# A change to a kernel

A Trainium2 kernel in raw Bass. Each change is traced through the code before it is run; then its result is given, and at the end why.

## The inputs

From the reference program:

~~~python
kernel_name = 'mk_flamingo_gated_d1_seqx_r4_f5d648'
~~~

The reference program's inputs, by name, type and shape:

~~~text
x: float32 [4, 512, 256]
ctx_2048: float32 [4, 512, 512]
g_xattn: float32 [1]
g_ffn: float32 [1]
L0_xattn_w_qkv: float32 [768, 256]
L0_xattn_w_proj: float32 [256, 256]
L0_xattn_b_proj: float32 [256]
L0_ffn_router_w: float32 [256, 8]
L0_ffn_w1: float32 [8, 256, 1024]
L0_ffn_w2: float32 [8, 1024, 256]
L0_ffn_bias: float32 [1, 1, 256]
~~~

## The kernel

This version passes the check below. Parts that the changes do not touch are left out, as marked.

~~~python
from contextlib import ExitStack
import concourse.bass as bass
from concourse import mybir
ALU = mybir.AluOpType
ACT = mybir.ActivationFunctionType
F32 = mybir.dt.float32
F32R = mybir.dt.float32r
BF16 = mybir.dt.bfloat16
U32 = mybir.dt.uint32
I32 = mybir.dt.int32
AX_X = mybir.AxisListType.X
P = 128
B, T, C = 4, 512, 256
H, D = 16, 16
TC = 512
NKEY = TC + T
KT = NKEY // P
QT = T // P
G, HG = 4, 4
NGROUP = B * G
E, F, TOPK = 8, 1024, 2
NTOK = B * T
CAP = NTOK // E
SLOTS = TOPK * CAP
NSLOT = E * SLOTS
ROW = C + TOPK + 1
NPART = 3
PAIRS = [(0, 0), (0, 1), (0, 2), (1, 0), (1, 1), (2, 0)]
KROWS = len(PAIRS) * D
AROWS = KROWS + NPART
EPS = 1e-5
ROOT_SEED = 1597463007.0
NEWTON = 3
NORM_LINKS = 6 + 3 * NEWTON
NOBODY = 1 << 20
DROPPED = 1 << 16
SLOTS_PER_GROUP = 16
STEPS = NGROUP * SLOTS_PER_GROUP
PERIOD = G * SLOTS_PER_GROUP
LEAD = 24
TURN = PERIOD - LEAD
NP = 4
def steps_at(c):
    s, p, g = c % SLOTS_PER_GROUP, c % PERIOD, c // SLOTS_PER_GROUP
    behind = 1 <= g <= NGROUP
    if behind and s == 1:
        yield "copy_out", g - 1
    if c < STEPS:
        yield "scores", c
    if 2 <= c <= STEPS and s % 2 == 0:
        yield "values", (s // 2 - 1) % KT
    if s % 2 and c + LEAD < STEPS:
        yield "max", c + LEAD - 1
        yield "max", c + LEAD
    if behind and s == 1 and g + 3 < NGROUP:
        yield "load", g + 3
    if s == 2 and g >= 3 and g + 1 < NGROUP:
        yield "set_v", g + 1
    if behind and s == 5:
        yield "turn_out", g - 1
    if s == 10 and g + 1 < NGROUP:
        yield "turn_max", g + 1
    for name in ROUTE_AT.get(p, []) if c >= PERIOD else []:
        yield name, c // PERIOD - 1
ROUTE_AT = {7: ["attn_t0"], 8: ["attn_t1"], 12: ["proj0"], 14: ["proj1"], 15: ["norm2"],
            23: ["x1_t0"], 24: ["x1_t1"], 29: ["router"], 31: ["top2"], 34: ["ranks"], 37: ["scatter"]}
SHARED = ("turn_out", "turn_max", "attn_t0", "attn_t1", "proj0", "proj1", "x1_t0", "x1_t1", "router",
          "ranks")
TURNS = 2 * G + 8
class Tally:
    def __init__(self):
        self.n, self.reg, self.per = 0, None, 0
    def step(self, m=1):
        self.n += m
    def at(self, d=0):
        return self.n + d if self.reg is None else self.reg * self.per + (self.n + d)
    def begin(self, reg, per):
        self.reg, self.per, self.n0 = reg, per, self.n
    def end(self, turns):
        assert self.n - self.n0 == self.per, (self.n - self.n0, self.per)
        self.n, self.reg = self.n0 + self.per * turns, None
def build(nc, x_in, ctx_kT, ctx_v, g_x, g_f, w_qkvT, w_projT, b_proj, router_w, w1, w2, bias, out):
    stack = ExitStack()
    phase1 = ExitStack()
    phase2 = ExitStack()
    def sb(name, shape, dt, where=stack):
        return where.enter_context(nc.sbuf_tensor(name, shape, dt))
    def sem(name):
        return stack.enter_context(nc.semaphore(name))
    with stack:
# ... lines 91 to 99 left out
        bias_row = sb("bias_row", [P, C], F32)
        x_sb = sb("x_sb", [P, B * QT, C], F32)
        w1_raw = [sb("w1_raw0", [P, 2, F], F32)]
        w2_raw = [sb("w2_raw0", [P, F // P, C], F32)]
        stats = sb("stats", [P, QT, 6], F32)
        meanvar = sb("meanvar", [P, QT, 2], F32)
        rstd = sb("rstd", [P, QT], F32)
        var = sb("var", [P, QT], F32)
        held_p = sb("held_p", [P, 10], F32)
        held = sb("held", [P, 2], F32)
        root_t = sb("root_t", [P, QT], F32)
        v_stash = sb("v_stash", [P, 2, B, QT, C], F32, phase1)
        v_ones = sb("v_ones", [P, KT, H, 2 * D], F32, phase1)
        q6 = sb("q6", [P, H, T], BF16, phase1)
        k6 = sb("k6", [P, H, NKEY], BF16, phase1)
        o_t = sb("o_t", [P, T], F32, phase1)
        o_nat = sb("o_nat", [P, QT, C], F32, phase1)
        o_natT = sb("o_natT", [P, 2, T], F32, phase1)
        w_p = sb("w_p", [P, 2, C], F32, phase1)
        w_r = sb("w_r", [P, 2, E], F32, phase1)
        xd = sb("xd", [P, QT, ROW], F32, phase1)
        x1T = sb("x1T", [P, 2, T], F32, phase1)
        rden = sb("rden", [P, QT, HG], F32, phase1)
# ... lines 123 to 142 left out
        empty = sb("empty", [P, ROW], F32, phase1)
        with ExitStack() as early:
            xn = sb("xn", [P, QT, C], F32, early)
            xnT = sb("xnT", [P, 2, T], F32, early)
            w_qkv = sb("w_qkv", [P, 2, 3 * C], F32, early)
            qk = sb("qk", [P, 4, T], F32, early)
            ctxk = sb("ctxk", [P, 2, T], F32, early)
        pexp = [sb(f"pexp{i}", [P, HG, T], F32, phase1) for i in range(NP)]
        phase1.close()
        w1_raw.append(sb("w1_raw1", [P, 2, F], F32, phase2))
        w2_raw.append(sb("w2_raw1", [P, F // P, C], F32, phase2))
        xe = [sb(f"xe{i}", [P, SLOTS // P, ROW], F32, phase2) for i in range(2)]
        tok_u = [sb(f"tok_u{i}", [P, SLOTS // P], U32, phase2) for i in range(2)]
        xeT = [sb(f"xeT_{h}", [P, 2, SLOTS], F32R, phase2) for h in ("hi", "lo")]
        w1_p = [[sb(f"w1_{h}{i}", [P, 2, F], F32R, phase2) for h in ("hi", "lo")] for i in range(2)]
        w2_p = [[sb(f"w2_{h}{i}", [P, F // P, C], F32R, phase2) for h in ("hi", "lo")] for i in range(2)]
        hid = sb("hid", [P, 4, SLOTS], F32, phase2)
        hid_p = [sb(f"hid_{h}", [P, F // P, SLOTS], F32R, phase2) for h in ("hi", "lo")]
        y_sb = [sb(f"y_sb{i}", [P, SLOTS // P, C], F32, phase2) for i in range(2)]
        phase2.close()
        ps = stack.enter_context(nc.psum_tensor("ps", [P, 8, 512], F32))
        q_dram = nc.dram_tensor("q_parts", (B, NPART, C, T), BF16, kind="Internal").ap()
        k_dram = nc.dram_tensor("k_parts", (B, NPART, C, NKEY), BF16, kind="Internal").ap()
        slot_dram = nc.dram_tensor("slot_rows", (NSLOT, ROW), F32, kind="Internal").ap()
# ... lines 167 to 180 left out
        st_ready, exp_done = sem("scores_ready"), sem("exp_done")
        pv_done, o_copied = sem("pv_done"), sem("o_copied")
        v_set = sem("v_set")
        misc_ready, misc_free = sem("misc_ready"), sem("misc_free")
        shift_done = sem("shift_parts_done")
        x1_done, xd_done = sem("x1_done"), sem("xd_done")
        lexp_done, hot_done, slot_done = sem("lexp_done"), sem("hot_done"), sem("slot_done")
        res_done, res_out, scattered = sem("residual_done"), sem("residual_stored"), sem("scattered")
        w_raw_in = [sem(f"w_raw_in{i}") for i in range(2)]
        xe_in = [sem(f"xe_in{i}") for i in range(2)]
        xeT_ready, xeT_done = sem("xeT_ready"), sem("xeT_done")
        w_cut = sem("w_cut")
        h_ready, h_out, hid_done = sem("h_ready"), sem("h_out"), sem("hid_done")
        hhi_done, y_ready, y_done = sem("hhi_done"), sem("y_ready"), sem("y_done")
        tok_done, added, rows_added = sem("tok_done"), sem("added"), sem("rows_added")
        xd_free = sem("xd_free")
        def bank(i, n=1):
            return ps[:, i, :] if n == 1 else ps[:, i:i + n, :]
        MISC = bank(7)
        SPE = SLOTS // P
        FT = F // P
        def run_steps(eng, steps, tallies, turn=TURN):
            steps(0, turn)
            with eng.Fori(0, B - 1) as i:
                for t, per in tallies:
                    t.begin(i, per)
                steps(turn, turn + PERIOD, i)
                for t, per in tallies:
                    t.end(B - 1)
            steps(turn + PERIOD * (B - 1), STEPS + PERIOD)
        block = stack.enter_context(nc.Block())
        @block.sync
        def _(sp):
            sp.sem_inc(parts_out, 6 * 16)
            sp.dma_start(gates[:, 0:1], g_x.broadcast_to([P, 1])).then_inc(gate_in, 16)
            sp.dma_start(gates[:, 1:2], g_f.broadcast_to([P, 1])).then_inc(gate_in, 16)
            sp.dma_start(x_sb[:, :, :], x_in.rearrange("(t p) c -> p t c", p=P)).then_inc(x_in_s, 16)
            sp.dma_start(w_qkv[:, :, :], w_qkvT.rearrange("(k p) n -> p k n", p=P)).then_inc(w_in, 16)
            sp.dma_start(b_row[:, :], b_proj.broadcast_to([P, C])).then_inc(consts_in, 16)
            sp.dma_start(bias_row[:, :], bias.broadcast_to([P, C])).then_inc(consts_in, 16)
            sp.dma_start(w_p[:, :, :], w_projT.rearrange("(k p) n -> p k n", p=P)).then_inc(consts_in, 16)
            sp.dma_start(w_r[:, :, :], router_w.rearrange("(k p) n -> p k n", p=P)).then_inc(consts_in, 16)
# ... lines 223 to 227 left out
            with sp.Fori(0, B) as b:
# ... lines 229 to 236 left out
                for i in range(NPART):
                    sp.dma_start(q_dram[bass.ds(b, 1), i].rearrange("a (m p) t -> p (a m) t", p=P),
                                 parts[:, i, 0:2, :]).then_inc(parts_out, 16)
                    sp.dma_start(k_dram[bass.ds(b, 1), i, :, TC:NKEY].rearrange("a (m p) t -> p (a m) t", p=P),
                                 parts[:, i, 2:4, :]).then_inc(parts_out, 16)
            def load_weights(e, k):
                sp.dma_start(w1_raw[k][:, :, :], w1[bass.ds(e, 1)].rearrange("a (k p) f -> p (a k) f", p=P)) \
                    .then_inc(w_raw_in[k], 16)
                sp.dma_start(w2_raw[k][:, :, :], w2[bass.ds(e, 1)].rearrange("a (k p) c -> p (a k) c", p=P)) \
                    .then_inc(w_raw_in[k], 16)
            def load_rows(e, k):
                sp.dma_start(xe[k][:, :, :], slot_dram[bass.ds(e * SLOTS, SLOTS), :]
                             .rearrange("(s p) c -> p s c", p=P)).then_inc(xe_in[k], 16)
            def load_group(b, g):
                for r, (pq, pk) in enumerate(PAIRS):
                    sp.dma_start(q6[r * D:(r + 1) * D, HG * g:HG * (g + 1), :],
                                 q_dram[bass.ds(b, 1), pq, HG * D * g:HG * D * (g + 1), :]
                                 .rearrange("a (h d) t -> d (a h) t", d=D)).then_inc(qk_in[g], 16)
                    sp.dma_start(k6[r * D:(r + 1) * D, HG * g:HG * (g + 1), :],
                                 k_dram[bass.ds(b, 1), pk, HG * D * g:HG * D * (g + 1), :]
                                 .rearrange("a (h d) t -> d (a h) t", d=D)).then_inc(qk_in[g], 16)
# ... lines 258 to 267 left out
            def shift_rows(g):
                shifts.step()
                sp.wait_ge(shift_done, shifts.at())
                for i in range(NPART):
                    sp.dma_start(q6[KROWS + i:KROWS + i + 1, HG * g:HG * (g + 1), :]
                                 .rearrange("o h (q t) -> o (h q) t", t=P),
                                 neg_parts[:, i, :]).then_inc(shift_in[g], 16)
            def steps(c0, c1, i=0):
                for c in range(c0, c1):
                    for what, n in steps_at(c):
                        if what == "scores":
                            st.step(2)
                        elif what == "load":
                            sp.wait_ge(st_ready, st.at(-4))
                            load_group(i + n // G, n % G)
                        elif what == "turn_max":
                            shift_rows(n % G)
            shift_rows(0)
            run_steps(sp, steps, [(st, 2 * PERIOD), (shifts, G)], turn=2)
            sp.wait_ge(pv_done, NGROUP * KT)
            sp.wait_ge(scattered, B * QT * TOPK * 16)
            sp.wait_ge(res_out, B * 16)
            load_rows(0, 0)
            load_weights(1, 1)
            load_rows(1, 1)
            def reload(n, k):
                sp.wait_ge(w_cut, n + 1)
                load_weights(n + 2, k)
                sp.wait_ge(y_done, (n + 1) * SPE + 2)
                load_rows(n + 2, k)
            with sp.Fori(0, (E - 2) // 2) as j:
                reload(j * 2, 0)
                reload(j * 2 + 1, 1)
            sp.wait_ge(added, E * SPE * 16)
        @block.gpsimd
        def _(pool):
            link_n = Tally()
            def link(ins):
                ins.then_inc(chain_p, 1)
                link_n.step()
                pool.wait_ge(chain_p, link_n.at())
            def touch(k):
                return pool.tensor_tensor(held_p[:, k:k + 1], held_p[:, 9:10], held_p[:, 9:10], ALU.mult)
            def hold(k):
                touch(k).then_inc(chain_p, 1)
                link_n.step()
            def copy(dst, src):
                names = {2: "p (a) -> p a", 3: "p (a b) -> p a b", 4: "p (a b c) -> p a b c"}[len(src.shape)]
                units = {k: 1 for k in "abc"[:len(src.shape) - 2]}
                one = held_p[0:src.shape[0], 9:10].rearrange(names, **units)
                return pool.tensor_tensor(dst, src, one.to_broadcast(list(src.shape)), ALU.mult)
            def spread(row, n):
                return row[:, :].rearrange("p (o c) -> p o c", o=1).to_broadcast([P, n, C])
            pool.sem_inc(cparts_done, 1)
# ... lines 322 to 338 left out
            link(pool.memset(empty[:, :], 0.0))
            pool.memset(empty[:, C + TOPK:ROW], float(NOBODY)).then_inc(empty_done, 1)
            def batch(b):
                pool.wait_ge(ctxk_in, (b + 1) * 16)
                pool.wait_ge(cparts_out, (b + 1) * (3 * 16))
                link(copy(c_parts[:, 0], ctxk[:, :, :]))
                link(pool.tensor_tensor(ctxk[:, :, :], ctxk[:, :, :], c_parts[:, 0], ALU.subtract))
                link(copy(c_parts[:, 1], ctxk[:, :, :]))
                pool.tensor_tensor(c_parts[:, 2], ctxk[:, :, :], c_parts[:, 1], ALU.subtract) \
                    .then_inc(cparts_done, 1)
# ... lines 349 to 357 left out
            def set_v(b, g):
                for half in range(2):
                    ins = copy(
                        v_ones[:, half * QT:(half + 1) * QT, HG * g:HG * (g + 1), 0:D],
                        v_stash[:, half, bass.ds(b, 1), :, HG * D * g:HG * D * (g + 1)]
                        .rearrange("p o t (h d) -> p (o t) h d", d=D))
                ins.then_inc(v_set, 1)
            for g in range(G):
                set_v(0, g)
            def cut_max():
                pool.wait_ge(misc_free, turn.at())
                link(copy(neg_parts[:, 0, :], neg_m[:, :]))
                link(pool.tensor_tensor(neg_m[:, :], neg_m[:, :], neg_parts[:, 0, :], ALU.subtract))
                link(copy(neg_parts[:, 1, :], neg_m[:, :]))
                pool.tensor_tensor(neg_parts[:, 2, :], neg_m[:, :], neg_parts[:, 1, :], ALU.subtract) \
                    .then_inc(shift_done, 1)
            turn.step()
            cut_max()
            pool.wait_ge(gates_done, 1)
            pool.wait_ge(consts_in, 4 * 16)
            pool.tensor_scalar(bias_row[:, :], bias_row[:, :], tanh_g[:, 1:2], None, ALU.mult)
            link(pool.tensor_scalar(b_row[:, :], b_row[:, :], tanh_g[:, 0:1], None, ALU.mult))
            pool.wait_ge(xn_done, B)
            pool.tensor_tensor(x_sb[:, :, :], x_sb[:, :, :], spread(b_row, B * QT), ALU.add).then_inc(xb_done, 1)
            def steps(c0, c1, i=0):
                for c in range(c0, c1):
                    for what, n in steps_at(c):
                        if what in SHARED:
                            turn.step()
                        if what == "values":
                            pv.step()
                        elif what == "set_v":
                            pool.wait_ge(pv_done, pv.at(-1 - 2 * KT))
                            set_v(i + n // G, n % G)
                        elif what == "turn_max":
                            pool.wait_ge(shift_in[(n - 1) % G], (i + ((n - 1) // G + 1)) * (16 * NPART))
                            cut_max()
                        elif what == "scatter":
                            rt.step()
                            pool.wait_ge(xd_done, rt.at())
                            rows = x_sb[:, bass.ds(i * QT + n * QT, QT), :]
                            pool.tensor_tensor(rows, rows, spread(bias_row, QT), ALU.add).then_inc(res_done, 1)
                            pool.wait_ge(empty_out, 16)
                            pool.wait_ge(slot_done, rt.at())
                            hold(0)
                            for t in range(QT):
                                for k in range(TOPK):
                                    pool.indirect_dma_start(
                                        out=slot_dram, out_offset=bass.IndirectOffsetOnAxis(
                                            ap=slot_u[:, t, k:k + 1], axis=0),
                                        in_=xd[:, t, :], in_offset=None,
                                        bounds_check=NSLOT - 1, oob_is_err=False).then_inc(scattered, 16)
                            pool.wait_ge(res_done, rt.at())
                            hold(1)
                            pool.dma_start(out[bass.ds(i * T + n * T, T), :].rearrange("(q p) c -> p q c", p=P),
                                           rows).then_inc(res_out, 16)
                            pool.wait_ge(scattered, rt.at() * (QT * TOPK * 16))
                            touch(2).then_inc(xd_free, 1)
            run_steps(pool, steps, [(pv, G * KT), (turn, TURNS), (rt, 1), (link_n, 3 * G + 2)])
            def add_rows(n, k):
                pool.wait_ge(tok_done, n + 1)
                link(touch(8))
                for s in range(SPE):
                    pool.wait_ge(y_done, n * SPE + (s + 3))
                    hold(3 + s)
                    pool.indirect_dma_start(
                        out=out, out_offset=bass.IndirectOffsetOnAxis(ap=tok_u[k][:, s:s + 1], axis=0),
                        in_=y_sb[k][:, s, :], in_offset=None, bounds_check=NTOK - 1, oob_is_err=False,
                        compute_op=ALU.add).then_inc(added, 16)
                pool.wait_ge(added, n * (SPE * 16) + SPE * 16)
                touch(7).then_inc(rows_added, 1)
            pool.wait_ge(res_out, B * 16)
            with pool.Fori(0, E // 2) as j:
                link_n.begin(j, 2 * (SPE + 1))
                add_rows(j * 2, 0)
                add_rows(j * 2 + 1, 1)
                link_n.end(E // 2)
        @block.scalar
        def _(act):
            act.sem_inc(qkv_out, 6)
            act.sem_inc(xnT_done, 2)
            act.sem_inc(h_out, 4)
            act.wait_ge(gate_in, 32)
            act.activation(tanh_g[:, :], gates[:, :], ACT.Tanh).then_inc(gates_done, 1)
            with act.Fori(0, B) as b:
                for k in range(2):
                    act.wait_ge(xnT_ready, b * 2 + (k + 1))
                    act.activation(xnT[:, k, :], bank(k), ACT.Copy).then_inc(xnT_done, 1)
                act.wait_ge(parts_done, b + 1)
                for m in range(4):
# ... lines 448 to 450 left out
                for j in range(2):
                    act.wait_ge(qkv_ready, b * 6 + (5 + j))
                    act.activation(v_stash[:, 1, bass.ds(b, 1), 2 * j:2 * j + 2, :].rearrange("p o t c -> p (o t c)"),
                                   bank(6 + j), ACT.Copy).then_inc(qkv_out, 1)
            st, kt_n, turn, oc, rt, tmax = (Tally() for _ in range(6))
            def evict(dst, scale=1.0, src=MISC):
                turn.step()
                act.wait_ge(misc_ready, turn.at())
                return act.activation(dst, src, ACT.Copy, scale=scale).then_inc(misc_free, 1)
            def turn_max():
                tmax.step()
                evict(neg_m[:, :], -1.0, MISC[0:SLOTS_PER_GROUP, 0:P])
            def steps(c0, c1, i=0):
                for c in range(c0, c1):
                    for what, n in steps_at(c):
                        if what == "scores":
                            kt, pair = c % SLOTS_PER_GROUP // 2, c % 2
                            buf = pexp[kt % NP]
                            if pair == 0:
                                kt_n.step()
                                if c >= 2 * NP:
                                    act.wait_ge(pv_done, kt_n.at(-NP))
                            for j in range(2):
                                st.step()
                                act.wait_ge(st_ready, st.at())
                                act.activation(buf[:, 2 * pair + j, :], bank(4 + j), ACT.Exp).then_inc(exp_done, 1)
                        elif what == "copy_out":
                            oc.step()
                            act.wait_ge(pv_done, oc.at() * KT)
                            act.wait_ge(misc_ready, turn.at())
                            act.activation(o_t[:, :], bank(6), ACT.Copy).then_inc(o_copied, 1)
                        elif what == "turn_max":
                            act.wait_ge(shift_done, tmax.at())
                            turn_max()
                        elif what in ("attn_t0", "attn_t1"):
                            evict(o_natT[:, int(what[-1]), :])
                        elif what in ("x1_t0", "x1_t1"):
                            evict(x1T[:, int(what[-1]), :])
                        elif what in SHARED:
                            turn.step()
                        elif what == "top2":
                            rt.step()
                            act.wait_ge(misc_free, turn.at())
                            act.activation(lexp[:, :, :], lshift[:, :, :], ACT.Exp).then_inc(lexp_done, 1)
            turn_max()
            act.wait_ge(parts_done, B + 1)
            act.wait_ge(cparts_done, B + 1)
            run_steps(act, steps, [(st, 2 * PERIOD), (kt_n, G * KT), (turn, TURNS), (oc, G), (rt, 1), (tmax, G)])
            with act.Fori(0, E) as e:
                for f in range(FT):
                    act.wait_ge(h_ready, e * FT + (f + 1))
                    act.wait_ge(hid_done, e * FT + (f + 1))
                    act.activation(hid[:, f % 4, :], bank(2 + f % 4), ACT.Gelu_apprx_tanh).then_inc(h_out, 1)
                    act.wait_ge(h_out, e * FT + (f + 5))
                    act.activation(hid_p[0][:, f, :], hid[:, f % 4, :], ACT.Copy).then_inc(hhi_done, 1)
        @block.vector
        def _(dve):
            link_n = Tally()
            def link(ins):
                ins.then_inc(chain_v, 1)
                link_n.step()
                dve.wait_ge(chain_v, link_n.at())
            def hold():
                dve.tensor_copy(held[:, 0:1], held[:, 1:2]).then_inc(chain_v, 1)
                link_n.step()
            def x_row(b, t):
                return x_sb[:, bass.ds(b * QT + t, 1), :].rearrange("p o c -> p (o c)")
            def layer_norm(dst, b, done):
# ... lines 519 to 535 left out
                for t in range(QT):
                    ins = dve.tensor_scalar(dst[:, t, 0:C], x_row(b, t), meanvar[:, t, 0:1],
                                            rstd[:, t:t + 1], ALU.subtract, ALU.mult)
                ins.then_inc(done, 1)
            def cut(b):
                dve.wait_ge(qkv_out, b * 6 + 10)
                dve.wait_ge(parts_out, (b + 1) * (6 * 16))
                link(dve.tensor_copy(parts[:, 0], qk[:, :, :]))
                link(dve.tensor_tensor(qk[:, :, :], qk[:, :, :], parts[:, 0], ALU.subtract))
                link(dve.tensor_copy(parts[:, 1], qk[:, :, :]))
                dve.tensor_tensor(parts[:, 2], qk[:, :, :], parts[:, 1], ALU.subtract).then_inc(parts_done, 1)
            dve.sem_inc(parts_done, 1)
            dve.sem_inc(hid_done, 4)
            dve.sem_inc(y_done, 2)
            dve.memset(k6[KROWS:P, 0:1, :], 1.0).then_inc(one_row, 1)
            link(dve.memset(held[:, :], 0.0))
            dve.wait_ge(x_in_s, 16)
# ... lines 553 to 561 left out
            def row_max(u):
                unit.step()
                dve.wait_ge(s_ready, unit.at())
                group, j = u // SLOTS_PER_GROUP, u % SLOTS_PER_GROUP
                dve.reduce_max(mx[:, group % 2, j:j + 1], bank(2 * (u % 2), 2).rearrange("p a t -> p (a t)"),
                               AX_X).then_inc(max_done, 1)
            def wait_turn():
                turn.step()
                dve.wait_ge(misc_ready, turn.at())
            def per_row(x, n, shape):
                return x.rearrange("p (q o) -> p q o", o=1).to_broadcast(shape)
            def steps(c0, c1, i=0):
                for c in range(c0, c1):
                    for what, n in steps_at(c):
# ... lines 576 to 587 left out
                        elif what in ("proj0", "proj1"):
# ... lines 589 to 592 left out
                            dve.scalar_tensor_tensor(out=rows, in0=MISC, scalar=tanh_g[:, 0:1], in1=rows,
                                                     op0=ALU.mult, op1=ALU.add).then_inc(misc_free, 1)
                        elif what == "norm2":
                            dve.wait_ge(misc_free, turn.at())
                            rt.step()
                            dve.wait_ge(xd_free, rt.at())
                            layer_norm(xd, i + n, x1_done)
                        elif what == "router":
# ... lines 601 to 603 left out
                            dve.tensor_tensor(lshift[:, :, :], lg, per_row(lmax[:, :], E, [P, QT, E]),
                                              ALU.subtract).then_inc(misc_free, 1)
                        elif what == "top2":
                            dve.wait_ge(lexp_done, rt.at())
                            link(dve.tensor_reduce(lsum[:, :], lexp[:, :, :], AX_X, ALU.add))
                            link(dve.reciprocal(lsum[:, :], lsum[:, :]))
# ... lines 610 to 620 left out
                            for k in range(TOPK):
                                ins = dve.tensor_tensor(
                                    hot[:, :, k * E:(k + 1) * E],
                                    iota_e[:, :].rearrange("p (o e) -> p o e", o=1).to_broadcast([P, QT, E]),
                                    per_row(top_ef[:, :, k], E, [P, QT, E]), ALU.is_equal)
                            ins.then_inc(hot_done, 1)
                            dve.tensor_scalar(xd[:, :, C:C + TOPK], top[:, :, 0:TOPK], tanh_g[:, 1:2], None, ALU.mult)
                            dve.tensor_copy(xd[:, :, C + TOPK:ROW].rearrange("p q o -> p (q o)"),
                                            token_no[:, bass.ds((i + n) * QT, QT)]).then_inc(xd_done, 1)
                        elif what == "ranks":
                            wait_turn()
# ... lines 632 to 640 left out
                            dve.tensor_tensor(carry[:, :], carry[:, :], hot_sum[:, :], ALU.add)
                            link(dve.tensor_tensor(pos[:, :, :], pos[:, :, :], over[:, :, :], ALU.add))
                            link(dve.tensor_tensor(pos[:, :, :], pos[:, :, :], hot[:, :, :], ALU.mult))
                            link(dve.tensor_reduce(slot_f[:, :, :], pos[:, :, :].rearrange("p q (k e) -> p q k e", e=E),
                                                   AX_X, ALU.add))
                            dve.tensor_copy(slot_u[:, :, :], slot_f[:, :, :]).then_inc(slot_done, 1)
                        elif what in SHARED:
                            turn.step()
            for u in range(LEAD):
                row_max(u)
            turn.step()
            run_steps(dve, steps, [(unit, PERIOD), (turn, TURNS), (rt, 1),
                                   (link_n, G + NORM_LINKS + 1 + 8 + 4)])
            def cut_weights(k, step):
                if step in (0, 3):
                    raw, hi = (w1_raw, w1_p) if step == 0 else (w2_raw, w2_p)
                    return dve.tensor_copy(hi[k][0][:, :, :], raw[k][:, :, :])
                raw, part = (w1_raw, w1_p) if step < 3 else (w2_raw, w2_p)
                flat = [x[:, :, :].rearrange("p a b -> p (a b)") for x in (part[k][1], raw[k], part[k][0])]
                half = slice((step % 3 - 1) * F, (step % 3) * F)
                return dve.tensor_tensor(flat[0][:, half], flat[1][:, half], flat[2][:, half], ALU.subtract)
            def cut_rows(n, k):
                dve.wait_ge(rows_added, n + 1)
                dve.tensor_copy(tok_u[k][:, :], xe[k][:, :, ROW - 1]).then_inc(tok_done, 1)
                for c in range(2):
                    dve.wait_ge(xeT_ready, n * 2 + (c + 1))
                    link(dve.tensor_copy(xeT[0][:, c, :], bank(c)))
                    dve.tensor_tensor(xeT[1][:, c, :], bank(c), xeT[0][:, c, :], ALU.subtract).then_inc(xeT_done, 1)
            def results(n, k):
                for s in range(SPE):
                    dve.wait_ge(y_ready, n * SPE + (s + 1))
                    w = C + s * P // CAP
                    dve.tensor_scalar(y_sb[k][:, s, :], bank(6 + s % 2)[:, 0:C], xe[k][:, s, w:w + 1], None,
                                      ALU.mult).then_inc(y_done, 1)
            def hidden(n, k, more):
                if more:
                    cut_in(n + 1, 1 - k)
                for f in range(FT):
                    dve.wait_ge(hhi_done, n * FT + (f + 1))
                    dve.tensor_tensor(hid_p[1][:, f, :], hid[:, f % 4, :], hid_p[0][:, f, :], ALU.subtract) \
                        .then_inc(hid_done, 1)
                    if more and f < 6:
                        ins = cut_weights(1 - k, f)
                        if f == 5:
                            ins.then_inc(w_cut, 1)
                        else:
                            link(ins)
            def cut_in(n, k):
                dve.wait_ge(w_raw_in[k], raw_n(n, k))
            def raw_n(n, k):
                return (n - k) * 16 + 32
            dve.wait_ge(xe_in[0], 16)
            cut_in(0, 0)
            for step in range(5):
                link(cut_weights(0, step))
            cut_weights(0, 5).then_inc(w_cut, 1)
            cut_rows(0, 0)
            hidden(0, 0, True)
            def expert(n, k, more=True):
                dve.wait_ge(xe_in[k], (n - k) * 8 + 16)
                cut_rows(n, k)
                results(n - 1, 1 - k)
                hidden(n, k, more)
            with dve.Fori(0, (E - 2) // 2) as j:
                link_n.begin(j, 2 * (2 + 5))
                expert(j * 2 + 1, 1)
                expert(j * 2 + 2, 0)
                link_n.end((E - 2) // 2)
            expert(E - 1, 1, more=False)
            results(E - 1, 1)
        @block.tensor
        def _(pe):
            pe.wait_ge(w_in, 16)
            pe.wait_ge(consts_done, 1)
            with pe.Fori(0, B) as b:
                pe.wait_ge(xn_done, b + 1)
                for k in range(2):
# ... lines 718 to 738 left out
            def max_scores(u, i=0):
                g, j = u // SLOTS_PER_GROUP, u % SLOTS_PER_GROUP
                head, qt = g % G * HG + j // QT, j % QT
                if j == 0:
                    pe.wait_ge(qk_in[g % G], (i + (g // G + 1)) * (2 * 16 * len(PAIRS)))
                if u >= 2:
                    pe.wait_ge(max_done, unit.at(-1))
                for half in range(2):
                    mm = pe.matmul(bank(2 * (u % 2) + half), q6[0:KROWS, head, qt * P:(qt + 1) * P],
                                   k6[0:KROWS, head, half * 512:(half + 1) * 512], start=True, stop=True)
                mm.then_inc(s_ready, 1)
                unit.step()
            def take_turn(u=None):
                if u is None:
                    pe.wait_ge(misc_free, turn.at())
                turn.step()
            def turn_max(g, first=False):
                pe.wait_ge(max_done, group_units(g))
                take_turn(0 if first else None)
                pe.transpose(MISC[0:SLOTS_PER_GROUP, 0:P], mx[:, g % 2, :], ident[:, :]).then_inc(misc_ready, 1)
            tm = Tally()
            def group_units(g):
                tm.step()
                return tm.at() * SLOTS_PER_GROUP
            def steps(c0, c1, i=0):
                for c in range(c0, c1):
                    s = c % SLOTS_PER_GROUP
                    for what, n in steps_at(c):
                        if what == "max":
                            max_scores(n, i)
                        elif what == "scores":
# ... lines 770 to 772 left out
                            for j in range(2):
# ... lines 774 to 776 left out
                                pe.matmul(bank(4 + j), k6[0:AROWS, head, kt * P:(kt + 1) * P], q6[0:AROWS, head, :],
                                          start=True, stop=True).then_inc(st_ready, 1)
                                st.step()
                        elif what == "values":
# ... lines 781 to 801 left out
                        elif what in ("attn_t0", "attn_t1", "x1_t0", "x1_t1"):
# ... lines 803 to 806 left out
                            if what == "x1_t0":
                                pe.wait_ge(x1_done, rt.at())
                            src = o_nat if what[0] == "a" else xd
                            for q in range(QT):
# ... lines 811 to 829 left out
                        elif what == "ranks":
                            take_turn()
                            pe.wait_ge(hot_done, rt.at())
                            n16 = TOPK * E
                            for t in range(QT):
# ... lines 835 to 840 left out
            def to_out(c):
                return -1 if c < STEPS else 0
# ... lines 843 to 847 left out
            run_steps(pe, steps, [(unit, PERIOD), (st, 2 * PERIOD), (pv, G * KT), (turn, TURNS), (group, G),
                                  (rt, 1), (tm, G)])
            def rows(n, k):
                pe.wait_ge(xe_in[k], (n - k) * 8 + 16)
                for c in range(2):
                    for s in range(SPE):
                        mm = pe.transpose(bank(c)[:, s * P:(s + 1) * P], xe[k][:, s, c * P:(c + 1) * P], ident[:, :])
                    mm.then_inc(xeT_ready, 1)
            PASSES = [(0, 0), (0, 1), (1, 0)]
            def hidden(n, k):
                pe.wait_ge(w_cut, n + 1)
                pe.wait_ge(xeT_done, (n + 1) * 2)
                for f in range(FT):
                    pe.wait_ge(h_out, n * FT + (f + 1))
                    terms = [(c, a, b) for c in range(2) for a, b in PASSES]
                    for c, a, b in terms:
                        mm = pe.matmul(bank(2 + f % 4), w1_p[k][a][:, c, f * P:(f + 1) * P], xeT[b][:, c, :],
                                       start=(c, a, b) == terms[0], stop=(c, a, b) == terms[-1])
                    mm.then_inc(h_ready, 1)
            def results(n, k):
                pe.wait_ge(hid_done, (n + 1) * FT + 4)
                for s in range(SPE):
                    pe.wait_ge(y_done, n * SPE + (s + 1))
                    terms = [(f, a, b) for f in range(FT) for a, b in PASSES]
                    for f, a, b in terms:
                        mm = pe.matmul(bank(6 + s % 2)[:, 0:C], hid_p[a][:, f, s * P:(s + 1) * P], w2_p[k][b][:, f, :],
                                       start=(f, a, b) == terms[0], stop=(f, a, b) == terms[-1])
                    mm.then_inc(y_ready, 1)
            rows(0, 0)
            hidden(0, 0)
            with pe.Fori(0, (E - 2) // 2) as j:
                rows(j * 2 + 1, 1)
                results(j * 2, 0)
                hidden(j * 2 + 1, 1)
# ... lines 882 to 888 left out
_OUT = ((B, T, C), "float32")
def kernel(**inputs):
# ... lines 891 to 911 left out
    args = [nc.dram_tensor(k, v.shape, mybir.dt.from_np(v.dtype), kind="ExternalInput").ap()
            for k, v in arrays.items()]
    args.append(nc.dram_tensor("out", (NTOK, C), F32, kind="ExternalOutput").ap())
# ... lines 915 to 918 left out
~~~

## The check

Each version is built for the chip and then run in the instruction-level simulator with its race detector on. The run must end, and the outputs must be finite and agree with the reference within bounds. A version can fail by a data race, a semaphore race, a deadlock, NaN or inf, wrong values, a read of memory that it has not written, or a refusal by the build. The simulator fills memory that was never written with NaN and refuses most reads of bytes that still belong to an earlier tile.

## Change 1, to the kernel above

~~~diff
--- before.py
+++ after.py
@@ -108,10 +108,10 @@
         held_p = sb("held_p", [P, 10], F32)
         held = sb("held", [P, 2], F32)
         root_t = sb("root_t", [P, QT], F32)
+        k6 = sb("k6", [P, H, NKEY], BF16, phase1)
+        q6 = sb("q6", [P, H, T], BF16, phase1)
         v_stash = sb("v_stash", [P, 2, B, QT, C], F32, phase1)
         v_ones = sb("v_ones", [P, KT, H, 2 * D], F32, phase1)
-        q6 = sb("q6", [P, H, T], BF16, phase1)
-        k6 = sb("k6", [P, H, NKEY], BF16, phase1)
         o_t = sb("o_t", [P, T], F32, phase1)
         o_nat = sb("o_nat", [P, QT, C], F32, phase1)
         o_natT = sb("o_natT", [P, 2, T], F32, phase1)
@@ -149,13 +149,15 @@
             ctxk = sb("ctxk", [P, 2, T], F32, early)
         pexp = [sb(f"pexp{i}", [P, HG, T], F32, phase1) for i in range(NP)]
         phase1.close()
+        w1_p = [[sb(f"w1_{h}0", [P, 2, F], F32R, phase2) for h in ("hi", "lo")]]
+        w2_p = [[sb(f"w2_{h}0", [P, F // P, C], F32R, phase2) for h in ("hi", "lo")]]
         w1_raw.append(sb("w1_raw1", [P, 2, F], F32, phase2))
         w2_raw.append(sb("w2_raw1", [P, F // P, C], F32, phase2))
         xe = [sb(f"xe{i}", [P, SLOTS // P, ROW], F32, phase2) for i in range(2)]
         tok_u = [sb(f"tok_u{i}", [P, SLOTS // P], U32, phase2) for i in range(2)]
         xeT = [sb(f"xeT_{h}", [P, 2, SLOTS], F32R, phase2) for h in ("hi", "lo")]
-        w1_p = [[sb(f"w1_{h}{i}", [P, 2, F], F32R, phase2) for h in ("hi", "lo")] for i in range(2)]
-        w2_p = [[sb(f"w2_{h}{i}", [P, F // P, C], F32R, phase2) for h in ("hi", "lo")] for i in range(2)]
+        w1_p.append([sb(f"w1_{h}1", [P, 2, F], F32R, phase2) for h in ("hi", "lo")])
+        w2_p.append([sb(f"w2_{h}1", [P, F // P, C], F32R, phase2) for h in ("hi", "lo")])
         hid = sb("hid", [P, 4, SLOTS], F32, phase2)
         hid_p = [sb(f"hid_{h}", [P, F // P, SLOTS], F32R, phase2) for h in ("hi", "lo")]
         y_sb = [sb(f"y_sb{i}", [P, SLOTS // P, C], F32, phase2) for i in range(2)]
@@ -189,13 +191,16 @@
         w_raw_in = [sem(f"w_raw_in{i}") for i in range(2)]
         xe_in = [sem(f"xe_in{i}") for i in range(2)]
         xeT_ready, xeT_done = sem("xeT_ready"), sem("xeT_done")
-        w_cut = sem("w_cut")
+        w_hi, w1_lo, w2_lo = sem("w_hi"), sem("w1_lo"), sem("w2_lo")
         h_ready, h_out, hid_done = sem("h_ready"), sem("h_out"), sem("hid_done")
         hhi_done, y_ready, y_done = sem("hhi_done"), sem("y_ready"), sem("y_done")
         tok_done, added, rows_added = sem("tok_done"), sem("added"), sem("rows_added")
         xd_free = sem("xd_free")
         def bank(i, n=1):
             return ps[:, i, :] if n == 1 else ps[:, i:i + n, :]
+        def pieces(x):
+            flat = x[:, :, :].rearrange("p a b -> p (a b)")
+            return [flat[:, 0:F], flat[:, F:2 * F]]
         MISC = bank(7)
         SPE = SLOTS // P
         FT = F // P
@@ -284,14 +289,15 @@
                             shift_rows(n % G)
             shift_rows(0)
             run_steps(sp, steps, [(st, 2 * PERIOD), (shifts, G)], turn=2)
+            sp.wait_ge(st_ready, 2 * STEPS)
+            load_weights(1, 1)
             sp.wait_ge(pv_done, NGROUP * KT)
             sp.wait_ge(scattered, B * QT * TOPK * 16)
-            sp.wait_ge(res_out, B * 16)
             load_rows(0, 0)
-            load_weights(1, 1)
             load_rows(1, 1)
             def reload(n, k):
-                sp.wait_ge(w_cut, n + 1)
+                sp.wait_ge(w1_lo, n * 2 + 2)
+                sp.wait_ge(w2_lo, n * 2 + 2)
                 load_weights(n + 2, k)
                 sp.wait_ge(y_done, (n + 1) * SPE + 2)
                 load_rows(n + 2, k)
@@ -379,11 +385,17 @@
             link(pool.tensor_scalar(b_row[:, :], b_row[:, :], tanh_g[:, 0:1], None, ALU.mult))
             pool.wait_ge(xn_done, B)
             pool.tensor_tensor(x_sb[:, :, :], x_sb[:, :, :], spread(b_row, B * QT), ALU.add).then_inc(xb_done, 1)
+            def cut_w1(n, k):
+                for j, (lo, raw, hi) in enumerate(zip(pieces(w1_p[k][1]), pieces(w1_raw[k]), pieces(w1_p[k][0]))):
+                    pool.wait_ge(w_hi, n * 4 + (j + 1))
+                    pool.tensor_tensor(lo, raw, hi, ALU.subtract).then_inc(w1_lo, 1)
             def steps(c0, c1, i=0):
                 for c in range(c0, c1):
                     for what, n in steps_at(c):
                         if what in SHARED:
                             turn.step()
+                        if what == "norm2" and c >= STEPS:
+                            cut_w1(0, 0)
                         if what == "values":
                             pv.step()
                         elif what == "set_v":
@@ -394,9 +406,6 @@
                             cut_max()
                         elif what == "scatter":
                             rt.step()
-                            pool.wait_ge(xd_done, rt.at())
-                            rows = x_sb[:, bass.ds(i * QT + n * QT, QT), :]
-                            pool.tensor_tensor(rows, rows, spread(bias_row, QT), ALU.add).then_inc(res_done, 1)
                             pool.wait_ge(empty_out, 16)
                             pool.wait_ge(slot_done, rt.at())
                             hold(0)
@@ -407,6 +416,9 @@
                                             ap=slot_u[:, t, k:k + 1], axis=0),
                                         in_=xd[:, t, :], in_offset=None,
                                         bounds_check=NSLOT - 1, oob_is_err=False).then_inc(scattered, 16)
+                            pool.wait_ge(xd_done, rt.at())
+                            rows = x_sb[:, bass.ds(i * QT + n * QT, QT), :]
+                            pool.tensor_tensor(rows, rows, spread(bias_row, QT), ALU.add).then_inc(res_done, 1)
                             pool.wait_ge(res_done, rt.at())
                             hold(1)
                             pool.dma_start(out[bass.ds(i * T + n * T, T), :].rearrange("(q p) c -> p q c", p=P),
@@ -427,11 +439,16 @@
                 pool.wait_ge(added, n * (SPE * 16) + SPE * 16)
                 touch(7).then_inc(rows_added, 1)
             pool.wait_ge(res_out, B * 16)
-            with pool.Fori(0, E // 2) as j:
+            with pool.Fori(0, (E - 2) // 2) as j:
                 link_n.begin(j, 2 * (SPE + 1))
+                cut_w1(j * 2 + 1, 1)
                 add_rows(j * 2, 0)
+                cut_w1(j * 2 + 2, 0)
                 add_rows(j * 2 + 1, 1)
-                link_n.end(E // 2)
+                link_n.end((E - 2) // 2)
+            cut_w1(E - 1, 1)
+            add_rows(E - 2, 0)
+            add_rows(E - 1, 1)
         @block.scalar
         def _(act):
             act.sem_inc(qkv_out, 6)
@@ -457,6 +474,11 @@
                 turn.step()
                 act.wait_ge(misc_ready, turn.at())
                 return act.activation(dst, src, ACT.Copy, scale=scale).then_inc(misc_free, 1)
+            def cut_high(n, k):
+                act.wait_ge(w_raw_in[k], (n - k) * 16 + 32)
+                for raw, part in ((w1_raw, w1_p), (w2_raw, w2_p)):
+                    for hi, src in zip(pieces(part[k][0]), pieces(raw[k])):
+                        act.activation(hi, src, ACT.Copy).then_inc(w_hi, 1)
             def turn_max():
                 tmax.step()
                 evict(neg_m[:, :], -1.0, MISC[0:SLOTS_PER_GROUP, 0:P])
@@ -492,17 +514,27 @@
                             rt.step()
                             act.wait_ge(misc_free, turn.at())
                             act.activation(lexp[:, :, :], lshift[:, :, :], ACT.Exp).then_inc(lexp_done, 1)
+                        if what == "proj0" and c >= STEPS:
+                            cut_high(0, 0)
             turn_max()
             act.wait_ge(parts_done, B + 1)
             act.wait_ge(cparts_done, B + 1)
             run_steps(act, steps, [(st, 2 * PERIOD), (kt_n, G * KT), (turn, TURNS), (oc, G), (rt, 1), (tmax, G)])
-            with act.Fori(0, E) as e:
+            def hidden(n):
                 for f in range(FT):
-                    act.wait_ge(h_ready, e * FT + (f + 1))
-                    act.wait_ge(hid_done, e * FT + (f + 1))
+                    act.wait_ge(h_ready, n * FT + (f + 1))
+                    act.wait_ge(hid_done, n * FT + (f + 1))
                     act.activation(hid[:, f % 4, :], bank(2 + f % 4), ACT.Gelu_apprx_tanh).then_inc(h_out, 1)
-                    act.wait_ge(h_out, e * FT + (f + 5))
+                    act.wait_ge(h_out, n * FT + (f + 5))
                     act.activation(hid_p[0][:, f, :], hid[:, f % 4, :], ACT.Copy).then_inc(hhi_done, 1)
+            hidden(0)
+            with act.Fori(0, (E - 2) // 2) as j:
+                cut_high(j * 2 + 1, 1)
+                hidden(j * 2 + 1)
+                cut_high(j * 2 + 2, 0)
+                hidden(j * 2 + 2)
+            cut_high(E - 1, 1)
+            hidden(E - 1)
         @block.vector
         def _(dve):
             link_n = Tally()
@@ -646,67 +678,50 @@
                             dve.tensor_copy(slot_u[:, :, :], slot_f[:, :, :]).then_inc(slot_done, 1)
                         elif what in SHARED:
                             turn.step()
+                        if what == "x1_t1" and c >= STEPS:
+                            cut_w2(0, 0, 0)
+                            cut_w2(0, 0, 1)
+            def cut_w2(n, k, j):
+                dve.wait_ge(w_hi, n * 4 + (j + 3))
+                dve.tensor_tensor(pieces(w2_p[k][1])[j], pieces(w2_raw[k])[j], pieces(w2_p[k][0])[j],
+                                  ALU.subtract).then_inc(w2_lo, 1)
             for u in range(LEAD):
                 row_max(u)
             turn.step()
             run_steps(dve, steps, [(unit, PERIOD), (turn, TURNS), (rt, 1),
                                    (link_n, G + NORM_LINKS + 1 + 8 + 4)])
-            def cut_weights(k, step):
-                if step in (0, 3):
-                    raw, hi = (w1_raw, w1_p) if step == 0 else (w2_raw, w2_p)
-                    return dve.tensor_copy(hi[k][0][:, :, :], raw[k][:, :, :])
-                raw, part = (w1_raw, w1_p) if step < 3 else (w2_raw, w2_p)
-                flat = [x[:, :, :].rearrange("p a b -> p (a b)") for x in (part[k][1], raw[k], part[k][0])]
-                half = slice((step % 3 - 1) * F, (step % 3) * F)
-                return dve.tensor_tensor(flat[0][:, half], flat[1][:, half], flat[2][:, half], ALU.subtract)
             def cut_rows(n, k):
-                dve.wait_ge(rows_added, n + 1)
-                dve.tensor_copy(tok_u[k][:, :], xe[k][:, :, ROW - 1]).then_inc(tok_done, 1)
                 for c in range(2):
                     dve.wait_ge(xeT_ready, n * 2 + (c + 1))
                     link(dve.tensor_copy(xeT[0][:, c, :], bank(c)))
                     dve.tensor_tensor(xeT[1][:, c, :], bank(c), xeT[0][:, c, :], ALU.subtract).then_inc(xeT_done, 1)
+                dve.wait_ge(rows_added, n + 1)
+                dve.tensor_copy(tok_u[k][:, :], xe[k][:, :, ROW - 1]).then_inc(tok_done, 1)
             def results(n, k):
                 for s in range(SPE):
                     dve.wait_ge(y_ready, n * SPE + (s + 1))
                     w = C + s * P // CAP
                     dve.tensor_scalar(y_sb[k][:, s, :], bank(6 + s % 2)[:, 0:C], xe[k][:, s, w:w + 1], None,
                                       ALU.mult).then_inc(y_done, 1)
-            def hidden(n, k, more):
-                if more:
-                    cut_in(n + 1, 1 - k)
+            def hidden(n, k, first=False):
                 for f in range(FT):
                     dve.wait_ge(hhi_done, n * FT + (f + 1))
                     dve.tensor_tensor(hid_p[1][:, f, :], hid[:, f % 4, :], hid_p[0][:, f, :], ALU.subtract) \
                         .then_inc(hid_done, 1)
-                    if more and f < 6:
-                        ins = cut_weights(1 - k, f)
-                        if f == 5:
-                            ins.then_inc(w_cut, 1)
-                        else:
-                            link(ins)
-            def cut_in(n, k):
-                dve.wait_ge(w_raw_in[k], raw_n(n, k))
-            def raw_n(n, k):
-                return (n - k) * 16 + 32
-            dve.wait_ge(xe_in[0], 16)
-            cut_in(0, 0)
-            for step in range(5):
-                link(cut_weights(0, step))
-            cut_weights(0, 5).then_inc(w_cut, 1)
+                    if f in (1, 3) and not first:
+                        cut_w2(n, k, f // 2)
             cut_rows(0, 0)
-            hidden(0, 0, True)
-            def expert(n, k, more=True):
-                dve.wait_ge(xe_in[k], (n - k) * 8 + 16)
+            hidden(0, 0, first=True)
+            def expert(n, k):
                 cut_rows(n, k)
                 results(n - 1, 1 - k)
-                hidden(n, k, more)
+                hidden(n, k)
             with dve.Fori(0, (E - 2) // 2) as j:
-                link_n.begin(j, 2 * (2 + 5))
+                link_n.begin(j, 4)
                 expert(j * 2 + 1, 1)
                 expert(j * 2 + 2, 0)
                 link_n.end((E - 2) // 2)
-            expert(E - 1, 1, more=False)
+            expert(E - 1, 1)
             results(E - 1, 1)
         @block.tensor
         def _(pe):
@@ -855,7 +870,7 @@
                     mm.then_inc(xeT_ready, 1)
             PASSES = [(0, 0), (0, 1), (1, 0)]
             def hidden(n, k):
-                pe.wait_ge(w_cut, n + 1)
+                pe.wait_ge(w1_lo, n * 2 + 2)
                 pe.wait_ge(xeT_done, (n + 1) * 2)
                 for f in range(FT):
                     pe.wait_ge(h_out, n * FT + (f + 1))
@@ -865,11 +880,13 @@
                                        start=(c, a, b) == terms[0], stop=(c, a, b) == terms[-1])
                     mm.then_inc(h_ready, 1)
             def results(n, k):
-                pe.wait_ge(hid_done, (n + 1) * FT + 4)
+                pe.wait_ge(w2_lo, n * 2 + 2)
                 for s in range(SPE):
                     pe.wait_ge(y_done, n * SPE + (s + 1))
                     terms = [(f, a, b) for f in range(FT) for a, b in PASSES]
                     for f, a, b in terms:
+                        if s == 0 and (a, b) == PASSES[0]:
+                            pe.wait_ge(hid_done, n * FT + (f + 5))
                         mm = pe.matmul(bank(6 + s % 2)[:, 0:C], hid_p[a][:, f, s * P:(s + 1) * P], w2_p[k][b][:, f, :],
                                        start=(f, a, b) == terms[0], stop=(f, a, b) == terms[-1])
                     mm.then_inc(y_ready, 1)
~~~

### Trace

1. Hunks in order.
 - k6 and q6 become the first phase-1 tensors.
 - w1_p[0] and w2_p[0] become the first phase-2 tensors, with w1_raw1 and w2_raw1 next.
 - w_cut is replaced by w_hi, w1_lo and w2_lo; `pieces` is added.
 - SP: load_weights(1,1) moves up behind st_ready, the res_out wait goes, and reload waits on the two lo semaphores.
 - Pool: cut_w1 is added; the xd_done wait and bias add move behind the scatters; the tail loop is peeled.
 - ACT: cut_high is added and the expert loop is peeled.
 - DVE: cut_w2 replaces cut_weights, the tok_u copy moves later, and the xe_in waits go.
 - PE: hidden waits w1_lo; results waits w2_lo and then hid_done per f.

2. Overlay bytes per partition. k6 is 16*1024*2 = 32768 and q6 is 16*512*2 = 16384. In phase 2, w1_p[0] is 2*8192 and w2_p[0] is 2*8192, together 32768, which is exactly k6. The two raw buffers are 16384, exactly q6. xe is 2*4144, tok_u about 32 and xeT 2*4096, all inside v_stash (32768). w1_p[1] and w2_p[1] bring the offset past q6 to about 49280, through v_stash and v_ones (49152 together) and about 128 bytes into o_t. hid, hid_p and y_sb follow. The set of tensors is unchanged, so the total does not grow.

3. Is k6 dead when ACT writes over it? `if what == "proj0" and c >= STEPS` fires only at c = 256+12 = 268; the register loop covers c = 40..103, and the last range 232..319 holds one such c. Before that ACT waited `st_ready` up to 512 for its last exps. Max matmuls precede the last scores on PE, and the Trainium skill (TensorE) states that matmuls complete in program order. The loads into k6 were awaited by PE through qk_in. The overwrite is ordered. Pool (c=271) and DVE (c=280) write the lo parts only after w_hi, so they inherit that order.

4. Is q6 dead at the early load_weights(1,1)? SP waits `st_ready, 2 * STEPS` = 512, the final count. Every q6 reader is one of those matmuls or an earlier one. Its shift rows must have landed before the scores; that wait sits in the left-out lines 770-772. w1_raw0 and w2_raw0 are permanent; their load(0,0) is also unseen, but the old `cut_in(0, 0)` used the same count of 32.

5. Does dropping res_out on SP free something too soon? load_rows writes xe over v_stash. pv_done = NGROUP*KT covers the set_v reads through the v_set handshake. scattered = 4*4*2*16 = 512 covers slot_dram, xd and slot_u. What Pool still reads afterwards is rows of x_sb, bias_row and held_p: x_sb, bias_row and held_p are allocated in the permanent stack. Adding into `out` still waits `pool.wait_ge(res_out, B * 16)`. Nothing is exposed.

6. The scatter now reads xd after slot_done only. Is xd finished? DVE writes its last columns in top2 (p=31) with xd_done, then runs ranks (p=34), with linked instructions that wait on chain_v, before `slot_done`. The Trainium skill gives VectorE a strict FIFO queue, and those waits on later DVE instructions lie between. The xd writes are behind slot_done. The bias add still has xd_done before it, then res_done before the store; hold(0) and hold(1) remain, so link_n stays 3*G+2.

7. w_hi counts: four per expert, W1 halves first. Pool waits n*4+1 and n*4+2; DVE waits n*4+3 and n*4+4. For n=0 that is 1..4, for n=3 it is 13..16, for n=7 it is 29..32; ACT produces 32 in all. w1_lo and w2_lo have two per expert and one producer each. Raw waits: n=1,k=1 gives 32; n=2,k=0 gives 64; n=7,k=1 gives 128, which is four loads of 32. All match.

8. Buffer reuse. cut_high(2,0) overwrites the hi parts of expert 0 after ACT hidden(1), whose h_ready comes from PE matmuls behind results(0). So hidden(0) and results(0) are over, and they had awaited the lo cuts that read those hi parts. Pool's cut_w1(2,0) inherits this through w_hi. DVE cut_w2(3,1) runs after results(2) on DVE, hence after PE results(1). For raw, reload(n) waits w2_lo n*2+2, which implies all four hi cuts, and w1_lo for Pool's reads. cut_high(1,1) follows hidden(0), long after v_ones and v_stash died.

9. Can the engines wait in a ring? Pool runs cut_w1(1), add_rows(0), cut_w1(2), add_rows(1). cut_w1(1) needs cut_high(1), which follows ACT hidden(0). add_rows(0) needs tok_done 1 and DVE results(0), which sit in cut_rows(0) and expert(1) before DVE hidden(1). PE does rows(1), results(0), hidden(1); only hidden(1) needs cut_w1(1). cut_high(2) needs w_raw_in[0] at 64, from reload(0), which needs only w1_lo 2 and w2_lo 2. At a general n, DVE cut_rows(n) waits for older adds, preceded on Pool by cut_w1(n-1), already fed by ACT. At the end, cut_w1(7), add_rows(6), add_rows(7) follow loop trips 0..2 with adds 0..5. No ring closes. At c=271 Pool waits on ACT at c=268, whose inputs need no later Pool work.

10. Removed xe_in waits on DVE: the tok_u copy now follows both xeT_ready waits, whose PE transposes waited `xe_in[k]`. reload's load_rows waits y_done of results(n), later in DVE order than that copy. Covered. tok_u reuse keeps rows_added; that semaphore's starting value is in left-out code and its target is unchanged.

11. PE results: hid_done starts at 4, so f needs n*8+f+5; for n=0 this runs 5..12. The wait precedes pass (0,0) of each f at s=0, and passes (0,1) and (1,0) follow it. Later s find every f awaited. w2_lo covers hi and lo of both halves.

12. Link tallies: DVE expert has two links in cut_rows, so two experts give 4 = begin(j, 4). Pool's loop has 2*(1+4) = 10 = 2*(SPE+1); the cuts add none. Assertions hold.

13. Legality: ACT Copy into F32R already occurs for hid_p[0]. Pool tensor_tensor takes SBUF operands [128,1024] only, no PSUM; F32R output on Pool is new, and the Trainium skill does not say anything against or for it. F*2 = 2048 elements fits both weight layouts. DVE inputs all start at partition 0, so the quadrant warning does not apply. Values: lo is still raw minus the rounded hi.

14. Weighing: no count, order or overlay was found broken. The riskiest access is cut_high(0,0) over k6 while the final route runs, closed by ACT's own st_ready waits up to 512. Residual doubt is Pool's F32R write and the unseen lines. A pass is expected.

Verdict before the run: it passes the check (chance of passing: 84 in 100).

### Result

The version passed the check.

## Why change 1 passed

A near version read memory that it had not written, or went out of bounds:

~~~text
RuntimeError: Attempt to read data for sbuf tensor xe0 (id: 74) accessed memory that's potentially conflicting with
  - v_stash (line 87, 
~~~

From that version to this one:

~~~diff
--- before.py
+++ after.py
@@ -692,10 +692,10 @@
                                    (link_n, G + NORM_LINKS + 1 + 8 + 4)])
             def cut_rows(n, k):
-                dve.wait_ge(rows_added, n + 1)
-                dve.tensor_copy(tok_u[k][:, :], xe[k][:, :, ROW - 1]).then_inc(tok_done, 1)
                 for c in range(2):
                     dve.wait_ge(xeT_ready, n * 2 + (c + 1))
                     link(dve.tensor_copy(xeT[0][:, c, :], bank(c)))
                     dve.tensor_tensor(xeT[1][:, c, :], bank(c), xeT[0][:, c, :], ALU.subtract).then_inc(xeT_done, 1)
+                dve.wait_ge(rows_added, n + 1)
+                dve.tensor_copy(tok_u[k][:, :], xe[k][:, :, ROW - 1]).then_inc(tok_done, 1)
             def results(n, k):
                 for s in range(SPE):
~~~

The change drops `dve.wait_ge(xe_in[0], 16)` and the `xe_in[k]` wait in `expert`, so DVE no longer waits for its rows itself. It still reads them: `dve.tensor_copy(tok_u[k][:, :], xe[k][:, :, ROW - 1])`.

The cover is now indirect. PE's `rows` begins with `pe.wait_ge(xe_in[k], (n - k) * 8 + 16)` and its transposes raise `xeT_ready`. In this version the copy follows `dve.wait_ge(xeT_ready, n * 2 + (c + 1))`, so the load has landed. The later read in `results` follows `y_ready`, behind the same PE wait.

The near version has the copy first, behind only `rows_added`. That semaphore counts finished adds on Pool; in the printed lines nothing ties its first count to a load (its starting value is left out). DVE could then read `xe0` before `load_rows(0, 0)` filled it.

The new layout puts `xe0` at the first bytes of `v_stash`: 32768 + 16384 = 49152 from the phase-1 start in both phases. The message names `xe0` against `v_stash`; the reading instruction is likely the first `tok_u` copy.

The rule, from the code and the message: here a read of `xe` needs a wait chain back to the completion of the DMA that loads it. In the kernel before the change the direct `xe_in` waits protected the early copy.

The trace in hindsight. Step 10 decided it: it found the removed `xe_in` waits and closed them through `xeT_ready` and PE's wait. Step 2's layout agrees with the message, since 49152 is where both `v_stash` and `xe` start. 32768, 512, 49280 and 5..12 recount the same.

Steps 4 and 10 rested on left-out lines: step 4 for the shift-row wait and the load of expert 0's weights, step 10 for the start of `rows_added`. Step 5's handshake through `v_set` has its PE side unprinted, and step 9's order of older adds also assumes that start value.

The pass settles, for build and simulator, the F32R output on Pool that step 13 left open; a chip was not run.

To carry over. When an engine's own wait on a DMA is removed, check each of its reads of that buffer for an earlier wait on a signal that another engine sent after its own wait for the DMA; a read placed before that wait is not covered by it.
